# Gated cross-attention block followed by a routed mixture-of-experts feed-forward layer

A Trainium2 kernel in raw Bass, and a series of changes to it. Each change is traced through the code, then its result is given.

The scalar, vector and tensor engines walk the same `SLOTS` slots; 64 units of 128 tokens, in chunks of four, pass through peak scores, exponentiated scores, values and the output projection at the lags `LAG1`, `LAG2`, `LAGV` and `LAGO`. The tensor engine writes the PSUM buffers `m0`, `m1`, `m2`, `pv` and `sc`, the scalar and vector engines copy out of them, and the gpsimd engine spreads the softmax maxima into `MD` and scatters token records to DRAM. Groups of units are routed to experts in six steps (peak, lead, pick, count, place, gate) at the slots that `route_slots` gives (the last group in the second loop), and `whole_tiles` turns the counts into tiles. A second loop then runs the experts over `NT` tiles. Counting semaphores order the engines, and `link` makes the vector engine wait for its own instructions.

## The inputs

The reference program's inputs, by name, type and shape:

~~~text
x: float32 [128, 64, 128]
ctx_1024: float32 [128, 64, 128]
g_xattn: float32 [1]
g_ffn: float32 [1]
L0_xattn_W_q: float32 [128, 128]
L0_xattn_b_q: float32 [128]
L0_xattn_W_k: float32 [128, 128]
L0_xattn_b_k: float32 [128]
L0_xattn_W_v: float32 [128, 128]
L0_xattn_b_v: float32 [128]
L0_xattn_W_o: float32 [128, 128]
L0_xattn_b_o: float32 [128]
L0_ffn_w_red: float32 [128, 16]
L0_ffn_wg: float32 [8, 16]
L0_ffn_W1: float32 [8, 128, 256]
L0_ffn_b1: float32 [8, 256]
L0_ffn_W2: float32 [8, 256, 128]
L0_ffn_b2: float32 [8, 128]
~~~

## The kernel

This version passes the check below. Parts that the changes do not touch are left out, as marked.

~~~python
from contextlib import ExitStack
import concourse.bass as bass
from concourse import mybir
ALU = mybir.AluOpType
ACT = mybir.ActivationFunctionType
F32 = mybir.dt.float32
BF16 = mybir.dt.bfloat16
U32 = mybir.dt.uint32
I32 = mybir.dt.int32
AX_X = mybir.AxisListType.X
P = 128
D = 128
H = 16
DK = D // H
S = 64
B = 128
N = B * S
CU = 4
CT = CU * P
NC = N // CT
NU = N // P
RT = 4
HI = H // RT
EPS = 1e-5
ISC = float(DK) ** -0.5
NE = 8
GD = 16
HID = 256
HH = HID // P
NT = (N + NE * (P - 1)) // P
RW = D + 16
NX = NE + 1
DX = D + NX
R_MEAN, R_RSTD, R_GATE, R_ID = DX - 1, DX, DX + 1, DX + 2
ROWS = N + P
NB = 16
LAG1, LAG2, LAGV, LAGO = 3, 9, 10, 11
GROUPS = [(0, 12), (12, 24), (24, 36), (36, 44), (44, 52), (52, 56), (56, 60), (60, 64)]
LAST, LISTED = len(GROUPS) - 1, 3
EARLY = GROUPS[LISTED][1]
T1 = (EARLY * P - NE * (P - 1)) // P
T2 = NT - T1
SLOTS = NU + LAGO
def route_slots(g):
    r = GROUPS[g][1]
    if g <= LISTED:
        return r + 11, r + 12, r + 12, r + 13, r + 16, r + 17
    if g < LAST - 1:
        return r + 10, r + 11, r + 11, r + 12, r + 13, r + 13
    return r + 10, r + 10, r + 10, r + 11, r + 11, r + 12
def gated_block(nc, x, ctx_in, g_xattn, g_ffn, W_q, b_q, W_k, b_k, W_v, b_v, W_o, b_o, w_red, wg, W1, b1, W2, b2, out):
    es = ExitStack()
    with es:
        def sb(name, shape, dt=F32):
            return es.enter_context(nc.sbuf_tensor(name, shape, dt))
        def pb(name, shape, dt=F32):
            return es.enter_context(nc.psum_tensor(name, shape, dt))
        def sem(name):
            return es.enter_context(nc.semaphore(name))
        x_t = x.rearrange("(t two) s d -> (two s) t d", two=2)
        c_t = ctx_in.rearrange("(t two) s d -> (two s) t d", two=2)
        out_rows = out.rearrange("b s d -> (b s) d")
        records = nc.dram_tensor("records", [NE * ROWS + P, RW], F32, kind="Internal").ap()
        b2_parts = nc.dram_tensor("b2_parts", [3, NE * D], BF16, kind="Internal").ap()
        ident = sb("ident", [P, P])
        wq, wk = sb("wq", [P, D]), sb("wk", [P, D])
        wv = sb("wv", [P, 2, S])
        wqp, wkp = sb("wqp", [P, D]), sb("wkp", [P, D])
        brow, browp = sb("brow", [1, 2, D]), sb("browp", [1, 2, D])
        one, warm = sb("one", [1, 1]), sb("warm", [1, 1])
        b16 = sb("b16", [P, 2])
        bvc, bvb = sb("bvc", [P, 1]), sb("bvb", [P, D])
        bo, tgbo = sb("bo", [P, D]), sb("tgbo", [P, D])
        gx, tg, gf, tgf = (sb(n, [P, 1]) for n in ("gx", "tg", "gf", "tgf"))
        wox = sb("wox", [P, DX])
        wt = sb("wt", [P, 2, P])
        clog = sb("clog", [P, NX])
# ... lines 78 to 98 left out
        XR = sb("XR", [P, NU, RW])
        X = XR[:, :, 0:D]
        XC = [sb(f"XC{i}", [P, CU, D]) for i in range(3)]
        C = [sb(f"C{i}", [P, CU, D]) for i in range(2)]
# ... lines 103 to 116 left out
        V = [sb(f"V{i}", [P, CU, H, 32]) for i in range(3)]
        mx = [sb(f"mx{i}", [P, RT, P // RT]) for i in range(2)]
        mS = [sb(f"mS{i}", [P, P], BF16) for i in range(2)]
        MD = [sb(f"MD{i}", [P, 2, P], BF16) for i in range(2)]
        PT = [sb(f"PT{i}", [P, H, S]) for i in range(2)]
        TV = sb("TV", [P, 2 * CU, 32])
        rec = sb("rec", [P, 2 * CU, 2])
        NV = sb("NV", [P, 2 * CU, 2, DK])
        OT = [sb(f"OT{i}", [P, P]) for i in range(2)]
# ... lines 126 to 186 left out
        NQK, NWI, NWE = 4, 9, 1 + NE
        def pv_turn(k):
            return k - LAGV + 1
        def block_of(t, b):
            return slice(32 * t, 32 * t + 32), slice(S * b, S * b + S)
        def tokens(n, b):
            u = n % CU
            return slice(P * u + S * b, P * u + S * b + S)
# ... lines 195 to 200 left out
        def first_of_four(i):
            return (i if i < T1 else i - T1) % 4 == 0
        def four(i):
            return range(i, min(i + 4, T1 if i < T1 else NT))
        block = es.enter_context(nc.Block())
        @block.sync
        def _(sp):
            def load_x(c):
                sp.dma_start(XC[c % 3][:, :, :], x_t[:, CU * c:CU * c + CU]).then_inc(x_in[c % 3], 16)
            def load_c(c):
                sp.dma_start(C[c % 2][:, :, :], c_t[:, CU * c:CU * c + CU]).then_inc(c_in[c % 2], 16)
# ... lines 212 to 295 left out
            sp.wait_ge(blank_out, 16 * NE)
            sp.wait_ge(rec_late, 16 * (NU - EARLY))
            sp.wait_ge(row_ok, 2)
            for i in range(T1, NT):
# ... lines 300 to 303 left out
        def _(pool):
            nc.gpsimd.memset(one[:, :], 1.0).then_inc(one_ok, 1)
            nc.gpsimd.memset(mhalf[:, :], -0.5)
            nc.gpsimd.memset(ident[:, :], 0.0).then_inc(pstep, 1)
            pool.wait_ge(pstep, 1)
            nc.gpsimd.affine_select(out=ident[:, :], in_=ident[:, :], compare_op=ALU.not_equal, fill=1.0, base=0,
# ... lines 310 to 337 left out
            def gate_norm(c):
                pool.wait_ge(gsq_ok, CU * c + CU)
                if c >= 1:
                    pool.wait_ge(g_pay, c)
                nc.gpsimd.tensor_scalar(gve[:, :], gsq[c % 2][:, :], 1.0 / D, EPS, ALU.mult, ALU.add).then_inc(gve_ok, 1)
                pool.wait_ge(gve_ok, c + 1)
                nc.gpsimd.tensor_tensor(XR[:, CU * c:CU * c + CU, R_RSTD], gve[:, :], mhalf[:, :], ALU.pow).then_inc(g_pay, 1)
            def fold_bias(half):
                pool.wait_ge(w1_in, 16 * 2 * NE)
                r = slice(NE // 2 * half, NE // 2 * half + NE // 2)
                nc.gpsimd.tensor_tensor(w1[:, r, :], w1[:, r, :], w1l[:, r, :], ALU.subtract).then_inc(w1_ok, 1)
            def send(first, last):
                for u in range(first, last):
# ... lines 351 to 354 left out
                    nc.gpsimd.indirect_dma_start(out=records, out_offset=bass.IndirectOffsetOnAxis(ap=pos[:, u:u + 1], axis=0),
                                                 in_=XR[:, u, :], in_offset=None).then_inc(rec_out if u < EARLY else rec_late, 16)
            nc.gpsimd.memset(V[0][:, :, :, :], 0.0).then_inc(zero_p, 1)
            nc.gpsimd.memset(V[1][:, :, :, :], 0.0).then_inc(zero_p, 1)
# ... lines 359 to 366 left out
            def constants():
# ... lines 368 to 376 left out
                nc.gpsimd.iota(tile_i[:, :], pattern=[[1, T1]], base=0, channel_multiplier=0)
                nc.gpsimd.iota(pos[:, :].bitcast(I32), pattern=[[P, NU]], base=0, channel_multiplier=1).then_inc(pstep, 1)
                pool.wait_ge(pstep, 2)
                nc.gpsimd.affine_select(out=tri[:, :], in_=tri[:, :], compare_op=ALU.is_gt, fill=0.0, base=0,
# ... lines 381 to 387 left out
            def spread(c):
                pool.wait_ge(mS_ok, c + 1)
                if c == 0:
                    pool.wait_ge(imask_ok, 1)
                if c >= 2:
                    pool.wait_ge(s2_ps, CU * (c - 1))
                nc.gpsimd.tensor_tensor(MD[c % 2][:, :, :],
                                        mS[c % 2][:, :].rearrange("p (o t) -> p o t", o=1).to_broadcast([P, 2, P]),
                                        imask[:, :].rearrange("p (i o) -> p i o", o=1).to_broadcast([P, 2, P]),
                                        ALU.mult).then_inc(md_ok, 1)
            sent = 0
            for s in range(NC + 4):
# ... lines 400 to 423 left out
        def _(act):
# ... lines 425 to 431 left out
            def permuted(w, wp):
                nc.scalar.activation(wp[:, :].rearrange("p (t d i) -> p t d i", t=RT, d=DK),
                                     w[:, :].rearrange("p (t i d) -> p t d i", t=RT, d=DK), ACT.Copy).then_inc(perm_ok, 1)
            def permuted_biases():
                for i in range(2):
                    b_ = nc.scalar.activation(browp[:, i, :].rearrange("o (t d i) -> o t d i", t=RT, d=DK),
                                              brow[:, i, :].rearrange("o (t i d) -> o t d i", t=RT, d=DK), ACT.Copy)
                b_.then_inc(brow_ok, 1)
            permuted(wk, wkp)
            def bias_columns():
                act.wait_ge(bcol_ps, 1)
                nc.scalar.mul(b16[:, 0:1], m2[:, 0:1], ISC)
                nc.scalar.activation(b16[:, 1:2], m2[:, 1:2], ACT.Copy).then_inc(b16_ok, 1)
                act.wait_ge(b16_ok, 1)
                act.wait_ge(par_ok, 1)
                nc.scalar.activation(bkp[:, :], par[:, :], ACT.Copy, scale=b16[:, 1:2]).then_inc(bkp_ok, 1)
                act.wait_ge(bkp_ok, 1)
            def gate_exp(g):
                m = GROUPS[g][1] - GROUPS[g][0]
                act.wait_ge(diff_ok, g + 1)
                nc.scalar.activation(ey[:, 0:m, :], ex[:, 0:m, :], ACT.Exp).then_inc(ex_ok, 1)
            def gate_tanh(g):
                m = GROUPS[g][1] - GROUPS[g][0]
                act.wait_ge(diff_ok, g + 1)
                nc.scalar.activation(ey[:, 0:m, :], ex[:, 0:m, :], ACT.Tanh, scale=0.5).then_inc(ex_ok, 1)
            def squares(n):
                c, u = n // CU, n % CU
                act.wait_ge(x1_ok, n + 1)
                if n >= 1:
                    act.wait_ge(gsq_ok, n)
                if c >= 2 and u == 0:
                    act.wait_ge(g_pay, c - 1)
                nc.scalar.activation(dev2[:, :], X[:, n, :], ACT.Square, bias=XR[:, n, R_MEAN:R_MEAN + 1], scale=-1.0,
                                     accum_out=gsq[c % 2][:, u:u + 1]).then_inc(gsq_ok, 1)
            def reduced_weights():
                act.wait_ge(wgn_ps, 1)
                nc.scalar.activation(wredT[:, :], m2[0:GD, 0:P], ACT.Copy, accum_out=wmean[:, 0:1]).then_inc(wsum_ok, 1)
                act.wait_ge(wsum_ok, 1)
                nc.scalar.mul(wmean[:, 1:2], wmean[:, 0:1], -1.0 / D).then_inc(wsum_ok, 1)
                nc.scalar.activation(wgT[:, :], m2[0:GD, P:P + NE], ACT.Copy).then_inc(wgT_ok, 1)
                act.wait_ge(wsum_ok, 2)
                nc.scalar.activation(wredT[:, :], m2[0:GD, 0:P], ACT.Identity, bias=wmean[:, 1:2]).then_inc(wgT_ok, 1)
            def gate_weights_end():
                act.wait_ge(wc_ps, 1)
                nc.scalar.activation(wc[:, 0:NE], m2[:, 0:NE], ACT.Copy).then_inc(wc_ok, 1)
            def turned_weights():
                act.wait_ge(wt_ps, 1)
                nc.scalar.activation(wt[:, :, :].rearrange("p a c -> p (a c)"), pv[:, P:3 * P], ACT.Copy).then_inc(wt_ok, 1)
            def output_logits():
                act.wait_ge(woc_ps, 1)
                nc.scalar.activation(clog[:, :], pv[:, NX:2 * NX], ACT.Copy)
                nc.scalar.activation(wox[:, D:DX], pv[:, 0:NX], ACT.Copy).then_inc(wox_ok, 1)
            def turned_context(s):
                act.wait_ge(cT_ps, s + 1)
                if s >= 1:
                    act.wait_ge(v_ps, s)
                nc.scalar.activation(cT[:, :], m1[:, :], ACT.Copy).then_inc(cT_sb, 1)
            def keys(s):
                act.wait_ge(k_ps, s + 1)
                if s >= 1:
                    act.wait_ge(kd_in[(s - 1) % 2], 16 * HI * ((s - 1) // 2 + 1))
                nc.scalar.activation(kb[:, :], m1[:, :], ACT.Identity, bias=b16[:, 1:2]).then_inc(kb_ok, 1)
            def keys_turned(s):
                if s >= 3:
                    act.wait_ge(s2_ps, CU * (s - 2))
                for p in range(2):
                    i = nc.scalar.activation(kT[s % 3][:, :, :, p, :], m1[:, :].rearrange("r (u b k) -> r u b k", u=CU, b=2),
                                             ACT.Identity, bias=bkp[:, p:p + 1], scale=par[:, p:p + 1])
                i.then_inc(kT_ok, 1)
            def f_turned(k):
                act.wait_ge(f_tr, k + 1)
                if k >= 2:
                    act.wait_ge(f_h, k - 1)
                nc.scalar.activation(fxT[k % 2][:, :], sc[:, k % 2, 0:P], ACT.Copy).then_inc(f_xT, 1)
            def f_gelu(i):
                act.wait_ge(f_h, i + 1)
                if i >= 2:
                    act.wait_ge(f_o, i - 1)
                nc.scalar.activation(fgT[i % 2][:, :, :].rearrange("p m t -> p (m t)"), sc[:, 2 + i % 2, 0:HID],
                                     ACT.Gelu).then_inc(f_gT, 1)
            for k in range(SLOTS):
                s, j = k // CU, k % CU
                n = k - LAG2
                if 0 <= n < NU:
                    act.wait_ge(s2_ps, n + 1)
                    act.wait_ge(mxa_ok, min(k - LAG1 + 1, NU))
                    if n >= 2:
                        act.wait_ge(pv_ps, pv_turn(n - 2 + LAGV))
                    pt = PT[n % 2][:, :, :].rearrange("p (t i) q -> p t (i q)", t=RT)
                    nc.scalar.activation(pt[:, 0:2], sc[:, 0:2, 256:512], ACT.Exp)
                    act.wait_ge(mx_ok, min(k - LAG1 + 1, NU))
                    nc.scalar.activation(pt[:, 2:4], sc[:, 2:4, 256:512], ACT.Exp).then_inc(pt_ok, 1)
                if k == 7:
                    gate_weights_end()
                if k == 0:
                    turned_context(0)
                    permuted(wq, wqp)
                    permuted_biases()
                    bias_columns()
                    keys(0)
                if j == 0 and s < NC:
                    act.wait_ge(xT_ps, s + 1)
                    if s >= 2:
                        act.wait_ge(xw_ps, s - 1)
                    nc.scalar.activation(xT[s % 2][:, :], m0[:, :], ACT.Copy).then_inc(xT_sb, 1)
                if k == 0:
                    keys_turned(0)
                    act.wait_ge(w_in, 16 * NWI)
                    nc.scalar.activation(tg[:, :], gx[:, :], ACT.Tanh)
                    nc.scalar.activation(tgf[:, :], gf[:, :], ACT.Tanh).then_inc(tg_ok, 1)
                if j == 0 and 1 <= s < NC:
                    turned_context(s)
                if j == 1 and 1 <= s < NC:
                    keys(s)
                    keys_turned(s)
                if j == 2 and s < NC:
                    act.wait_ge(q_ps, s + 1)
                    if s >= 2:
                        act.wait_ge(s1_ps, CU * (s - 1))
                    nc.scalar.activation(qb[s % 2][:, :], m0[:, :], ACT.Identity, bias=b16[:, 0:1], scale=ISC).then_inc(qb_ok, 1)
                    if s >= 1:
                        act.wait_ge(qd_in[(s - 1) % 3], 16 * HI * ((s - 1) // 3 + 1))
                    nc.scalar.activation(Qf[:, :], m0[:, :], ACT.Identity, bias=b16[:, 0:1], scale=ISC).then_inc(qf_ok, 1)
                if j == 3 and s < NC:
                    act.wait_ge(v_ps, s + 1)
                    if s < 3:
                        act.wait_ge(zero_p, s + 1)
                    else:
                        act.wait_ge(pv_ps, pv_turn(CU * (s - 3) + CU - 1 + LAGV))
                    for p in range(2):
                        r = slice(S * p, S * p + S)
                        i = nc.scalar.activation(V[s % 3][r, :, :, DK * p:DK * p + DK].rearrange("p u h d -> p (u h) d"),
                                                 m1[r, :].rearrange("p (a d) -> p a d", d=DK), ACT.Copy)
                    i.then_inc(v_ok, 1)
                if j == 3 and 1 <= s < NC + 1:
                    act.wait_ge(xw_ps, s)
                    act.wait_ge(mT_ps, s)
                    if s >= 3:
                        act.wait_ge(md_ok, s - 2)
                    nc.scalar.activation(mS[(s - 1) % 2][:, :], m2[:, 0:P], ACT.Copy, scale=-1.0).then_inc(mS_ok, 1)
                    if s >= 2:
                        act.wait_ge(xwt_ps, s - 1)
                    nc.scalar.activation(xwT[:, :], m2[:, P:2 * P], ACT.Copy).then_inc(xwT_ok, 1)
                if k == 5:
                    reduced_weights()
                if k == 6:
                    turned_weights()
                if k == 9:
                    output_logits()
                if k - LAGO - 1 >= 0:
                    squares(k - LAGO - 1)
                if k in gate_at:
                    gate_exp(gate_at[k])
                if k == SLOTS - 3:
                    nc.scalar.activation(warm[:, :], one[:, :], ACT.Gelu)
                if k >= SLOTS - 2:
                    f_turned(k - SLOTS + 2)
                if k == SLOTS - 1:
                    f_gelu(0)
            for k in range(2, NT + 1):
                if k < NT:
                    f_turned(k)
                if k == 2:
                    squares(NU - 1)
                f_gelu(k - 1)
                if k == 7:
                    gate_tanh(LAST)
        @block.vector
        def _(dve):
            vc = [0]
            def link(i):
                vc[0] += 1
                i.then_inc(chain, 1)
                dve.wait_ge(chain, vc[0])
            link(nc.vector.memset(hsel[:, :], 0.0))
# ... lines 607 to 609 left out
            dve.wait_ge(ident_ok, 1)
            nc.vector.tensor_reduce(par[:, :], ident[:, :].rearrange("p (a l) -> p l a", l=2), AX_X, ALU.add).then_inc(par_ok, 1)
            nc.vector.memset(mx[0][:, :, :], 0.0)
            nc.vector.memset(mx[1][:, :, :], 0.0)
            nc.vector.memset(nrm[:, 3:4], 0.5)
            nc.vector.memset(wc[:, NX:32], 0.0)
# ... lines 616 to 619 left out
            def stat(n):
                c, u = n // CU, n % CU
                if u == 0:
                    dve.wait_ge(x_in[c % 3], 16 * (c // 3 + 1))
                if c >= 1:
                    dve.wait_ge(mv_ok, n - CU + 1)
                nc.vector.bn_stats(st[:, u, :], XC[c % 3][:, u, :]).then_inc(st_ok, 1)
# ... lines 627 to 662 left out
            def bias_row():
                dve.wait_ge(bvo_ps, 1)
                link(nc.vector.tensor_tensor(tgbo[:, :], m2[:, 128:128 + D], bo[:, :], ALU.add))
                dve.wait_ge(tg_ok, 1)
                link(nc.vector.tensor_scalar(tgbo[:, :], tgbo[:, :], tg[:, 0:1], None, ALU.mult))
                link(nc.vector.tensor_reduce(bmean[:, 0:1], tgbo[:, :], AX_X, ALU.add))
                nc.vector.tensor_scalar_mul(bmean[:, 1:2], bmean[:, 0:1], 1.0 / D).then_inc(tgbo_ok, 1)
# ... lines 670 to 682 left out
            def v_sums(i):
                dve.wait_ge(hsel_ok, 1)
                dve.wait_ge(zero_p, i + 1)
                nc.vector.tensor_copy(V[i][:, :, :, 2 * DK:2 * DK + 2].rearrange("p u h r -> p (u h) r"),
                                      hsel[:, :].rearrange("p (o l) -> p o l", o=1).to_broadcast([P, CU * H, 2])
                                      ).then_inc(vden_ok, 1)
            def gate_weights():
                dve.wait_ge(nrm_ok, 2)
                link(nc.vector.tensor_scalar_max(nrm[:, 2:3], nrm[:, 1:2], 1e-4))
                link(nc.vector.reciprocal(nrm[:, 0:1], nrm[:, 2:3]))
                nc.vector.tensor_scalar(wgn[:, :], wgs[:, :], nrm[:, 0:1], None, ALU.mult).then_inc(wgn_ok, 1)
            def x_logits(c):
                dve.wait_ge(xwt_ps, c + 1)
                dve.wait_ge(mS_ok, c + 1)
                dve.wait_ge(std_ok, c + 1)
                nc.vector.tensor_tensor(XR[:, CU * c:CU * c + CU, D:D + NE],
                                        m2[:, 2 * P:3 * P].rearrange("p (u r) -> p u r", u=CU)[:, :, 0:NE],
                                        std[c % 3][:, :].rearrange("p (u o) -> p u o", o=1).to_broadcast([P, CU, NE]),
                                        ALU.mult).then_inc(lgx_ok, 1)
            def split_biases():
                dve.wait_ge(we_in, 16)
                link(nc.vector.tensor_copy(bhl[:, 0, :], bw[:, :]))
                link(nc.vector.tensor_tensor(br[:, 0, :], bw[:, :], bhl[:, 0, :], ALU.subtract))
                link(nc.vector.tensor_copy(bhl[:, 1, :], br[:, 0, :]))
                link(nc.vector.tensor_tensor(br[:, 1, :], br[:, 0, :], bhl[:, 1, :], ALU.subtract))
                nc.vector.tensor_copy(bhl[:, 2, :], br[:, 1, :]).then_inc(bhl_ok, 1)
            def wide(ap, m):
                return ap.rearrange("p (u o) -> p u o", o=1).to_broadcast([P, m, NE])
            def per_expert(ap, m):
                return ap.rearrange("p (o e) -> p o e", o=1).to_broadcast([P, m, NE])
            def route_peak(g):
                f, l = GROUPS[g]
                m = l - f
                e_, c_ = ex[:, 0:m, :], col[:, :, 0:m]
                dve.wait_ge(x1_ok, l)
                link(nc.vector.tensor_tensor(e_, XR[:, f:l, D:D + NE], per_expert(clog[:, 0:NE], m), ALU.add))
                nc.vector.tensor_reduce(c_[:, 0], e_, AX_X, ALU.max).then_inc(peak_ok, 1)
            def route_lead(g):
                m = GROUPS[g][1] - GROUPS[g][0]
                e_, k_, c_ = ex[:, 0:m, :], ky[:, 0:m, :], col[:, :, 0:m]
                dve.wait_ge(peak_ok, g + 1)
                link(nc.vector.tensor_tensor(e_, e_, wide(c_[:, 0], m), ALU.subtract))
                nc.vector.scalar_tensor_tensor(out=k_, in0=e_, scalar=0.0, in1=per_expert(rank[:, :], m), op0=ALU.is_equal,
                                               op1=ALU.mult).then_inc(lead_ok, 1)
            def route_pick(g):
                f, l = GROUPS[g]
                m = l - f
                k_, c_ = ky[:, 0:m, :], col[:, :, 0:m]
                dve.wait_ge(lead_ok, g + 1)
                link(nc.vector.tensor_reduce(c_[:, 1], k_, AX_X, ALU.max))
                nc.vector.tensor_tensor(oh[:, f:l, :], k_, wide(c_[:, 1], m), ALU.is_equal).then_inc(oh_ok, 1)
            def route_count(g, counts):
                m = GROUPS[g][1] - GROUPS[g][0]
                start = base[g - 1] if g else ebase
                dve.wait_ge(cnt_ps, g + 1)
                nc.vector.tensor_tensor(base[g][:, :], counts[:, m * NE:(m + 1) * NE], start[:, :], ALU.add)
                nc.vector.tensor_tensor(ky[:, 0:m, :], counts[:, 0:m * NE].rearrange("p (u e) -> p u e", e=NE),
                                        per_expert(start[:, :], m), ALU.add).then_inc(cnt_rd, 1)
            def route_place(g):
                f, l = GROUPS[g]
                m = l - f
                e_, k_ = ex[:, 0:m, :], ky[:, 0:m, :]
                dve.wait_ge(cnt_rd, g + 1)
                link(nc.vector.tensor_tensor(k_, k_, oh[:, f:l, :], ALU.mult))
                with nc.allow_low_precision("whole numbers"):
                    nc.vector.tensor_reduce(pos[:, f:l], k_, AX_X, ALU.add).then_inc(pos_ok, 1)
                dve.wait_ge(g_pay, l // CU)
                nc.vector.tensor_tensor(e_, e_, XR[:, f:l, R_RSTD:R_RSTD + 1].to_broadcast([P, m, NE]), ALU.mult).then_inc(diff_ok, 1)
# ... lines 751 to 763 left out
            def running(a, b):
                w = 1
                while w < NE:
                    nc.vector.tensor_copy(tl[:, b, 0:w], tl[:, a, 0:w])
                    link(nc.vector.tensor_tensor(tl[:, b, w:NE], tl[:, a, w:NE], tl[:, a, 0:NE - w], ALU.add))
                    a, b, w = b, a, 2 * w
                return a
            def whole(ap, up):
                link(nc.vector.tensor_single_scalar(ti[:, 1, :], ap, 7, ALU.arith_shift_right))
                link(nc.vector.tensor_copy(tl[:, up, :], ti[:, 1, :]))
# ... lines 774 to 780 left out
            def tile_rows(first, count, jumps, shift):
# ... lines 782 to 784 left out
                link(nc.vector.tensor_scalar(rowf[:, 0:count], tile_no[:, 0:count], float(P), shift, ALU.mult, ALU.add))
                dve.wait_ge(eid_ok, 1 if first == 0 else 2)
                link(nc.vector.tensor_reduce(rsum[:, 0:count], cm, AX_X, ALU.add))
                link(nc.vector.tensor_tensor(rowf[:, 0:count], rowf[:, 0:count], rsum[:, 0:count], ALU.add))
                nc.vector.tensor_scalar_min(row[:, first:first + count], rowf[:, 0:count], float(NE * ROWS)).then_inc(row_ok, 1)
            def whole_tiles(part):
                if part == 0:
                    dve.wait_ge(const_ok, 1)
                    dve.wait_ge(cnt_rd, LISTED + 1)
                    link(nc.vector.tensor_tensor(ti[:, 0, :], base[LISTED][:, :], ebase[:, :], ALU.subtract))
                    whole(ti[:, 0, :], 0)
                if part == 1:
                    link(nc.vector.tensor_copy(tl[:, 1, :], tl[:, 0, :]))
                    running(1, 2)
                if part == 2:
                    nc.vector.memset(edge[:, 0:1], 0.0)
                    link(nc.vector.tensor_scalar_min(edge[:, 1:NE + 1], tl[:, 2, :], float(T1)))
                    link(nc.vector.tensor_scalar(tl[:, 4, :], tl[:, 0, :], float(-P), float(ROWS), ALU.mult, ALU.add))
                    link(nc.vector.tensor_tensor(tl[:, 5, :], edge[:, 1:NE + 1], edge[:, 0:NE], ALU.subtract))
                if part == 3:
                    tile_experts(0, T1, tl[:, 2, :])
                if part == 4:
                    tile_rows(0, T1, tl[:, 4, :], 0.0)
            def rest_tiles(part):
                if part == 0:
                    link(nc.vector.tensor_tensor(ti[:, 0, :], base[LAST][:, :], ebase[:, :], ALU.subtract))
# ... lines 811 to 837 left out
            def f_weights(i):
                if first_of_four(i):
                    dve.wait_ge(eid_ok, 1 if i < T1 else 2)
                    e_of.update(zip(four(i), nc.values_load_multi_w_load_instructions(
                        eid[0:1, four(i).start:four(i).stop], (mybir.EngineType.DVE,), min_val=0, max_val=NE - 1,
# ... lines 843 to 849 left out
            for k in range(SLOTS):
                s, j = k // CU, k % CU
                n = k - LAG1
                if 0 <= n < NU:
                    c, u = n // CU, n % CU
                    dve.wait_ge(s1_ps, n + 1)
                    if c >= 2 and u == 0:
                        dve.wait_ge(mT_ps, c - 1)
                    for t, done in ((0, mxa_ok), (2, mx_ok)):
                        nc.vector.tensor_reduce(mx[c % 2][:, t:t + 2, HI * u:HI * u + HI],
# ... lines 860 to 865 left out
                n = k - LAGO
                if 0 <= n < NU:
                    dve.wait_ge(pv_ps, pv_turn(k))
                    dve.wait_ge(xb_ok, n // CU + 1)
                    dve.wait_ge(lgx_ok, n // CU + 1)
                    nc.vector.scalar_tensor_tensor(out=XR[:, n, 0:DX], in0=pv[:, 2 * P:2 * P + DX], scalar=tg[:, 0:1], in1=XR[:, n, 0:DX],
                                                   op0=ALU.mult, op1=ALU.add).then_inc(x1_ok, 1)
                n = k - LAGV
                if 0 <= n < NU:
                    dve.wait_ge(tv_ok, n + 1)
                    nc.vector.reciprocal(rec[:, :, :], TV[:, :, 2 * DK:2 * DK + 2]).then_inc(rec_ok, 1)
                if 2 * CU <= k + 6 < NU:
                    stat_sum(k + 6)
                if 0 <= n < NU:
                    dve.wait_ge(rec_ok, n + 1)
                    nc.vector.tensor_tensor(NV[:, :, :, :], TV[:, :, 0:2 * DK].rearrange("p a (l d) -> p a l d", l=2),
                                            rec[:, :, :].rearrange("p a (l o) -> p a l o", o=1).to_broadcast([P, 2 * CU, 2, DK]),
                                            ALU.mult).then_inc(nv_ok, 1)
                if 2 * CU <= k + 7 < NU:
                    stat(k + 7)
                if 0 <= n < NU:
                    dve.wait_ge(nv_ok, n + 1)
                    nc.vector.transpose(OT[n % 2][:, :], NV[:, :, :, :].rearrange("p a l d -> p (a l d)")).then_inc(ot_ok, 1)
                if j == 1 and 2 <= s < NC + 2:
                    x_logits(s - 2)
                if k == 1:
                    gate_weights()
                    make_masks()
                if k == 2:
                    bias_row()
                if 5 <= k < 7:
                    i = nc.vector.memset(Qd[2][:, k - 5, :], 0.0)
                    if k == 6:
                        i.then_inc(zero_v, 1)
                if k == 10:
                    split_biases()
                if k in (3, 4, 7):
                    v_sums((3, 4, 7).index(k))
                if k in gate_done_at:
                    route_gate(gate_done_at[k])
                if k in peak_at:
                    route_peak(peak_at[k])
                if k in lead_at:
                    route_lead(lead_at[k])
                if k in pick_at:
                    route_pick(pick_at[k])
                if k in count_at:
                    route_count(count_at[k], m0)
                if k in place_at:
                    route_place(place_at[k])
                listed = route_slots(LISTED)[3]
                for part, at in enumerate((listed, listed + 1, listed + 9, listed + 10, listed + 11)):
                    if k == at:
                        whole_tiles(part)
                if k in (SLOTS - 4, SLOTS - 3):
                    f_weights(k - SLOTS + 4)
                if k >= SLOTS - 3:
                    f_norm(k - SLOTS + 3)
            def f_end(i):
                q = i % NB
                dve.wait_ge(f_o, i + 1)
                if i >= NB:
                    dve.wait_ge(scat[q], 16 * (i // NB))
                nc.vector.scalar_tensor_tensor(out=fo[q][:, :], in0=(m0, m1)[i % 2][:, 0:D], scalar=rr[q][:, R_GATE:R_GATE + 1],
                                               in1=rr[q][:, 0:D], op0=ALU.mult, op1=ALU.add).then_inc(f_out, 1)
            for k in range(2, NT + 2):
                if k == 6:
                    route_count(LAST, last_count)
                if k + 1 < NT:
                    f_norm(k + 1)
                if k == 2:
                    route_peak(LAST)
                    route_lead(LAST)
                if k == 3:
                    route_pick(LAST)
                if k == 7:
                    route_place(LAST)
                if k == 9:
                    route_gate(LAST)
# ... lines 945 to 948 left out
                f_end(k - 2)
        @block.tensor
        def _(pe):
            def setup_attention():
                pe.wait_ge(brow_ok, 1)
                pe.wait_ge(pstep, 1)
                for g in range(2):
                    i = nc.tensor.matmul(m2[:, g:g + 1], browp[0:1, g, :], one[0:1, 0:1], start=True, stop=True)
                i.then_inc(bcol_ps, 1)
            def setup_out():
                pe.wait_ge(bvb_ok, 1)
                pe.wait_ge(b16_ok, 1)
                nc.tensor.matmul(m2[:, 128:128 + D], bvb[:, :], wox[:, 0:D], start=True, stop=True).then_inc(bvo_ps, 1)
            def setup_gate():
                pe.wait_ge(w_in, 16 * NWI)
                pe.wait_ge(tgbo_ok, 1)
                nc.tensor.transpose(m2[0:GD, 0:P], wred[:, :], ident[:, :])
                pe.wait_ge(wgn_ok, 1)
                nc.tensor.transpose(m2[0:GD, P:P + NE], wgn[:, :], ident[0:NE, 0:NE]).then_inc(wgn_ps, 1)
            def setup_turn():
                nc.tensor.transpose(pv[:, P:2 * P], wox[:, 0:D], ident[:, :])
                nc.tensor.transpose(pv[:, 2 * P:3 * P], tgbo[:, :], ident[:, :]).then_inc(wt_ps, 1)
            def setup_logits():
                pe.wait_ge(wt_ok, 1)
# ... lines 973 to 977 left out
            def setup_gate_end():
                pe.wait_ge(wgT_ok, 2)
                nc.tensor.matmul(m2[:, 0:NE], wredT[:, :], wgT[:, :], start=True, stop=True).then_inc(wc_ps, 1)
            def scores2(n):
                c, u = n // CU, n % CU
# ... lines 983 to 1004 left out
            def peaks(k):
                n = k - LAG1
                if 0 <= n < NU:
# ... lines 1008 to 1011 left out
                    if n:
                        pe.wait_ge(mx_ok, n)
                    scores1(n)
            def scores(k):
                n = k - LAG2
                if 0 <= n < NU:
                    c = n // CU
                    if n % CU == 0:
                        pe.wait_ge(md_ok, c + 1)
                        pe.wait_ge(kT_ok, c + 1)
                        pe.wait_ge(qd_in[c % 3], 16 * HI * (c // 3 + 1))
# ... lines 1023 to 1025 left out
                    else:
                        pe.wait_ge(pt_ok, n)
                    pe.wait_ge(mx_ok, min(k - LAG1, NU))
                    scores2(n)
            def count(g, o):
# ... lines 1031 to 1040 left out
            def values(k):
# ... lines 1042 to 1045 left out
                if no >= 1:
                    pe.wait_ge(x1_ok, min(no, NU))
                last = None
                if 0 <= n < NU:
# ... lines 1050 to 1064 left out
                if 0 <= no < NU:
                    pe.wait_ge(ot_ok, no + 1)
                    last = nc.tensor.matmul(pv[:, 2 * P:2 * P + DX], OT[no % 2][:, :], wox[:, :], start=True, stop=True,
                                            skip_group_check=True)
                if last is not None:
                    last.then_inc(pv_ps, 1)
            def x_logits(c):
                pe.wait_ge(xT_sb, c + 1)
                pe.wait_ge(wc_ok, 1)
                if c >= 1:
                    pe.wait_ge(lgx_ok, c)
                for u in range(CU):
                    i = nc.tensor.matmul(m2[32 * u:32 * u + 32, P:2 * P], wc[:, :], xT[c % 2][:, P * u:P * u + P],
                                         start=True, stop=True, skip_group_check=True)
                i.then_inc(xw_ps, 1)
            def context(s):
                pe.wait_ge(c_in[s % 2], 16 * (s // 2 + 1))
                if s >= 1:
                    pe.wait_ge(v_ok, s)
                for u in range(CU):
                    i = nc.tensor.transpose(m1[:, P * u:P * u + P], C[s % 2][:, u, :], ident[:, :])
                i.then_inc(cT_ps, 1)
            def keys(s):
                pe.wait_ge(cT_sb, s + 1)
                if s == 0:
                    pe.wait_ge(perm_ok, 1)
                nc.tensor.matmul(m1[:, :], wkp[:, :], cT[:, :], start=True, stop=True).then_inc(k_ps, 1)
            def f_rows(k):
                pe.wait_ge(f_xn, k + 1)
                nc.tensor.transpose(sc[:, k % 2, 0:P], fx[k % 2][:, :], ident[:, :]).then_inc(f_tr, 1)
            def f_hidden(k):
                p = k % 2
                pe.wait_ge(f_xT, k + 1)
                pe.wait_ge(f_w, k + 1)
                for m in range(HH):
                    i = nc.tensor.matmul(sc[:, 2 + p, P * m:P * m + P],
                                         w1s[p][:, P * m:P * m + P],
                                         fxT[p][:, :], start=True, stop=True, skip_group_check=True)
                i.then_inc(f_h, 1)
            pe.wait_ge(ident_ok, 1)
            for k in range(SLOTS):
                s, j = k // CU, k % CU
                scores(k)
                peaks(k)
                if k == SLOTS - 1:
                    f_hidden(0)
                    f_rows(1)
                values(k)
                if k == SLOTS - 2:
                    f_rows(0)
                if j == 3 and 1 <= s < NC + 1:
                    x_logits(s - 1)
                    pe.wait_ge(mx_ok, CU * s)
                    nc.tensor.transpose(m2[:, 0:P], mx[(s - 1) % 2][:, :, :].rearrange("p t r -> p (t r)"),
                                        ident[:, :]).then_inc(mT_ps, 1)
                if j == 0 and s < NC:
                    if s == 0:
                        context(0)
                        keys(0)
                        setup_attention()
                    pe.wait_ge(xn_ok, s + 1)
                    if s >= 1:
                        pe.wait_ge(qf_ok, s)
                    for u in range(CU):
                        i = nc.tensor.transpose(m0[:, P * u:P * u + P], xn[:, u, :], ident[:, :])
                    i.then_inc(xT_ps, 1)
                    if s >= 1:
                        context(s)
                if j == 0 and 2 <= s < NC + 2:
                    pe.wait_ge(xwT_ok, s - 1)
                    nc.tensor.transpose(m2[:, 2 * P:3 * P], xwT[:, :], ident[:, :]).then_inc(xwt_ps, 1)
                if j == 1 and 1 <= s < NC:
                    keys(s)
                if j == 2 and s < NC:
                    pe.wait_ge(xT_sb, s + 1)
                    if s == 0:
                        pe.wait_ge(perm_ok, 2)
                    if k - 1 in count_at:
                        pe.wait_ge(cnt_rd, count_at[k - 1] + 1)
                    nc.tensor.matmul(m0[:, :], wqp[:, :], xT[s % 2][:, :], start=True, stop=True).then_inc(q_ps, 1)
                if j == 3 and s < NC:
                    pe.wait_ge(kb_ok, s + 1)
                    pe.wait_ge(kT_ok, s + 1)
                    for u in range(CU):
                        for b in range(2):
                            for p in range(2):
                                i = nc.tensor.matmul(m1[S * p:S * p + S, D * u + S * b:D * u + S * b + S],
                                                     cT[:, P * u + S * b:P * u + S * b + S], wv[:, p, :], start=True, stop=True,
                                                     skip_group_check=True)
                    i.then_inc(v_ps, 1)
                if k == 2:
                    setup_out()
                if k == 4:
                    setup_gate()
                if k == 5:
                    setup_turn()
                if k == 6:
                    setup_gate_end()
                if k == 8:
                    setup_logits()
                if k in count_at:
                    pe.wait_ge(xT_sb, min(s + 1, NC))
                    pe.wait_ge(qf_ok, min(s, NC))
                    count(count_at[k], m0)
            pe.wait_ge(eid_ok, 1)
# ... lines 1170 to 1172 left out
            def f_expert(k):
                e_of[k] = nc.values_load(eid[0:1, k:k + 1], (mybir.EngineType.PE,), min_val=0, max_val=NE - 1,
                                         skip_runtime_bounds_check_because="a count of experts, cut at the last one")
            def f_back(k):
                p = k % 2
# ... lines 1178 to 1181 left out
                o = (m0, m1)[p][:, 0:D]
                nc.tensor.matmul(o, pick[:, :], b2s[:, bass.ds(e, 1), :].rearrange("p o c -> p (o c)"),
                                 start=True, stop=False, skip_group_check=True)
                for m in range(HH):
# ... lines 1186 to 1205 left out
_INS = ["x", "ctx_1024", "g_xattn", "g_ffn", "L0_xattn_W_q", "L0_xattn_b_q", "L0_xattn_W_k", "L0_xattn_b_k",
        "L0_xattn_W_v", "L0_xattn_b_v", "L0_xattn_W_o", "L0_xattn_b_o", "L0_ffn_w_red", "L0_ffn_wg",
        "L0_ffn_W1", "L0_ffn_b1", "L0_ffn_W2", "L0_ffn_b2"]
def kernel(**inputs):
# ... lines 1210 to 1215 left out
    for name in _INS:
        a = _np.ascontiguousarray(inputs[name])
        arrays[f"in_{name}"] = a
        args.append(nc.dram_tensor(f"in_{name}", a.shape, _mybir.dt.from_np(a.dtype), kind="ExternalInput").ap())
    args.append(nc.dram_tensor("out_0", (B, S, D), F32, kind="ExternalOutput").ap())
# ... lines 1221 to 1224 left out
~~~

## The check

Each version is built for the chip and then run in the instruction-level simulator with its race detector on. The run must end, and the outputs must be finite and agree with the reference within bounds. A version can fail by a data race (a PSUM bank conflict among them), a semaphore race, a deadlock, NaN or inf, wrong values, a read of memory that it has not written, or a refusal by the build. The simulator fills memory that was never written with NaN and refuses most reads of bytes that still belong to an earlier tile.

## Change 1, to the kernel above

~~~diff
--- before.py
+++ after.py
@@ -914,7 +914,7 @@
                 if k in place_at:
                     route_place(place_at[k])
                 listed = route_slots(LISTED)[3]
-                for part, at in enumerate((listed, listed + 1, listed + 9, listed + 10, listed + 11)):
+                for part, at in enumerate((listed, listed + 1, listed + 5, listed + 6, listed + 7)):
                     if k == at:
                         whole_tiles(part)
                 if k in (SLOTS - 4, SLOTS - 3):
@@ -1133,6 +1133,9 @@
                 if j == 0 and 2 <= s < NC + 2:
                     pe.wait_ge(xwT_ok, s - 1)
                     nc.tensor.transpose(m2[:, 2 * P:3 * P], xwT[:, :], ident[:, :]).then_inc(xwt_ps, 1)
+                    pe.wait_ge(mx_ok, CU * (s - 1))
+                    nc.tensor.transpose(m2[:, 0:P], mx[s % 2][:, :, :].rearrange("p t r -> p (t r)"),
+                                        ident[:, :]).then_inc(mT_ps, 1)
                 if j == 1 and 1 <= s < NC:
                     keys(s)
                 if j == 2 and s < NC:
~~~

The change runs the last three parts of `whole_tiles` four slots earlier and adds a second transpose of `mx` into `m2[:, 0:P]`, with its own `mT_ps` increment, at `j == 0`. Two things are to be checked: whether every `mT_ps` count awaited stands for the transpose whose operand or result is then touched, and whether `tl`, `edge` and `eid` are ready and free at the earlier slots.

`mT_ps` now rises at `j == 3` for `s` = 1 to 16 and at `j == 0` for `s` = 2 to 17. The scalar engine still waits `act.wait_ge(mT_ps, s)` before copying `m2[:, 0:P]`. Up to `s` = 15 its `act.wait_ge(v_ps, s + 1)` in the same slot also covers the `j == 3` transpose: the `V` matmuls are issued after it, and the Trainium skill's TensorE page says matmuls complete in program order.

At `s` = 16, slot 67, `s < NC` is false and that cover is gone. `mT_ps` already stands at 15 + 15 = 30, so the wait for 16 passes at once. `xw_ps` 16 comes from `x_logits(15)`, just ahead of the transpose. The scalar engine can read `m2[:, 0:P]` while the tensor engine writes those columns of the bank.

At the other place, `running(1, 2)` leaves its sums in `tl[:, 2, :]` at slot 58, before the new slots 62 to 64. The printed routing steps name neither `tl` nor `edge`, so the collision in `m2` decides.

Verdict: it fails with a data race.

Result: the version failed with a data race.

~~~text
PsumBankConflict: PSUM bank conflict (core 0): Activation READ(m2) and the earlier PE WRITE(m2) both use PSUM bank 7, partitions 0-31, and nothing orders them: the earlier instruction is PE instruction #2798 and engine Activation is only synchronized with PE instructions through #2797. Two engines may not access one 2048-byte PSUM bank within the same 32-partition quadrant at the same time, reads included and whether or not their bytes overlap (here partitions 0-127 on PE and 0-127 on Activation): the bank is one single-ported RAM per partition and the hardware does not arbitrate. On trn2 the NEFF runs to completion and NRT reports TRAINIUM_NC_ERROR_TYPE_PSUM_COLLISION (NRT_EXEC_COMPLETED_WITH_ERR, code 1004), a colliding read can return corrupted data and a colliding Activation or DVE write is mostly dropped; measured for every pairing of a PE write, an Activation read or write and a DVE read or write in one block, clean across quadrants and across banks. Order the two with a semaphore wait, or put them on different banks. (neuron-cc's scheduler fences such pairs, in a pass concourse does not run; Tile serializes the accesses to each PSUM bank.)
[cut]
~~~

## Change 2, to the kernel above

~~~diff
--- before.py
+++ after.py
@@ -34,7 +34,7 @@
 R_MEAN, R_RSTD, R_GATE, R_ID = DX - 1, DX, DX + 1, DX + 2
 ROWS = N + P
 NB = 16
-LAG1, LAG2, LAGV, LAGO = 3, 9, 10, 11
+LAG1, LAG2, LAGV, LAGO = 4, 10, 11, 12
 GROUPS = [(0, 12), (12, 24), (24, 36), (36, 44), (44, 52), (52, 56), (56, 60), (60, 64)]
 LAST, LISTED = len(GROUPS) - 1, 3
 EARLY = GROUPS[LISTED][1]
@@ -44,10 +44,10 @@
 def route_slots(g):
     r = GROUPS[g][1]
     if g <= LISTED:
-        return r + 11, r + 12, r + 12, r + 13, r + 16, r + 17
+        return r + 12, r + 13, r + 14, r + 17, r + 18, r + (19 if g < LISTED else 18)
     if g < LAST - 1:
-        return r + 10, r + 11, r + 11, r + 12, r + 13, r + 13
-    return r + 10, r + 10, r + 10, r + 11, r + 11, r + 12
+        return r + 11, r + 12, r + 12, r + 13, r + 14, r + 14
+    return r + 11, r + 11, r + 11, r + 12, r + 12, r + 13
 def gated_block(nc, x, ctx_in, g_xattn, g_ffn, W_q, b_q, W_k, b_k, W_v, b_v, W_o, b_o, w_red, wg, W1, b1, W2, b2, out):
     es = ExitStack()
     with es:
@@ -563,12 +563,13 @@
                         i = nc.scalar.activation(V[s % 3][r, :, :, DK * p:DK * p + DK].rearrange("p u h d -> p (u h) d"),
                                                  m1[r, :].rearrange("p (a d) -> p a d", d=DK), ACT.Copy)
                     i.then_inc(v_ok, 1)
+                if j == 0 and 2 <= s < NC + 2:
+                    act.wait_ge(mT_ps, s - 1)
+                    if s >= 4:
+                        act.wait_ge(md_ok, s - 3)
+                    nc.scalar.activation(mS[s % 2][:, :], m2[:, 0:P], ACT.Copy, scale=-1.0).then_inc(mS_ok, 1)
                 if j == 3 and 1 <= s < NC + 1:
                     act.wait_ge(xw_ps, s)
-                    act.wait_ge(mT_ps, s)
-                    if s >= 3:
-                        act.wait_ge(md_ok, s - 2)
-                    nc.scalar.activation(mS[(s - 1) % 2][:, :], m2[:, 0:P], ACT.Copy, scale=-1.0).then_inc(mS_ok, 1)
                     if s >= 2:
                         act.wait_ge(xwt_ps, s - 1)
                     nc.scalar.activation(xwT[:, :], m2[:, P:2 * P], ACT.Copy).then_inc(xwT_ok, 1)
@@ -914,7 +915,7 @@
                 if k in place_at:
                     route_place(place_at[k])
                 listed = route_slots(LISTED)[3]
-                for part, at in enumerate((listed, listed + 1, listed + 9, listed + 10, listed + 11)):
+                for part, at in enumerate((listed, listed + 1, listed + 5, listed + 6, listed + 7)):
                     if k == at:
                         whole_tiles(part)
                 if k in (SLOTS - 4, SLOTS - 3):
@@ -1114,9 +1115,6 @@
                     f_rows(0)
                 if j == 3 and 1 <= s < NC + 1:
                     x_logits(s - 1)
-                    pe.wait_ge(mx_ok, CU * s)
-                    nc.tensor.transpose(m2[:, 0:P], mx[(s - 1) % 2][:, :, :].rearrange("p t r -> p (t r)"),
-                                        ident[:, :]).then_inc(mT_ps, 1)
                 if j == 0 and s < NC:
                     if s == 0:
                         context(0)
@@ -1133,6 +1131,9 @@
                 if j == 0 and 2 <= s < NC + 2:
                     pe.wait_ge(xwT_ok, s - 1)
                     nc.tensor.transpose(m2[:, 2 * P:3 * P], xwT[:, :], ident[:, :]).then_inc(xwt_ps, 1)
+                    pe.wait_ge(mx_ok, CU * (s - 1))
+                    nc.tensor.transpose(m2[:, 0:P], mx[s % 2][:, :, :].rearrange("p t r -> p (t r)"),
+                                        ident[:, :]).then_inc(mT_ps, 1)
                 if j == 1 and 1 <= s < NC:
                     keys(s)
                 if j == 2 and s < NC:
~~~

The change lengthens all four lags by one slot, shifts the routing and `whole_tiles` slots, and moves the `mx` transpose and the `mS` copy to `j == 0` of the next step. Two things are to be checked: whether `mT_ps`, `mS_ok` and `md_ok` still order every use of `mx`, `m2` and `MD`, and whether `kT`, `V`, `PT` and `OT` outlast their readers at the longer lags.

Chunk c fills `mx[c % 2]` in slots 4c+4 to 4c+7. The one transpose, at `s` = c+2, waits for `mx_ok` 4(c+1) and raises `mT_ps` to c+1. The `mS` copy waits for that count and for `md_ok` c-1; the refill of `mx[c % 2]` waits for `mT_ps` c-1. In `m2`, `xwT_ok` holds back both transposes, the vector engine's `x_logits(c)` waits for `mS_ok` c+1, and the next tensor write waits for `lgx_ok`. The bank has one user at a time. `spread` waits for `s2_ps` 4(c-1) before reusing `MD`.

`keys_turned(s)` waits for `s2_ps` 4(s-2), the count that the `Exp` ahead of it in slot 4s+1 already awaits. `V` waits for `pv_ps` 4s-8, raised in slot 4s+2, one slot earlier. `PT[n % 2]` waits for the values turn of unit n-2. The write of `OT[n % 2]` follows a `pv_ps` wait that covers the matmul reading unit n-1, hence n-2. The gate slots 55, 62, 66 and 70 each precede the next group's peak by one slot, as 61, 65 and 69 do in the kernel above, and the counts of groups 0 to 3 still fall at `j` equal to 1.

Verdict: it passes the check.

Result: the version passed the check.

## Change 3, on top of change 2

~~~diff
--- before.py
+++ after.py
@@ -577,7 +577,7 @@
                     reduced_weights()
                 if k == 6:
                     turned_weights()
-                if k == 9:
+                if k == 10:
                     output_logits()
                 if k - LAGO - 1 >= 0:
                     squares(k - LAGO - 1)
@@ -1115,6 +1115,9 @@
                     f_rows(0)
                 if j == 3 and 1 <= s < NC + 1:
                     x_logits(s - 1)
+                    pe.wait_ge(mx_ok, CU * s)
+                    nc.tensor.transpose(m2[:, 0:P], mx[(s - 1) % 2][:, :, :].rearrange("p t r -> p (t r)"),
+                                        ident[:, :]).then_inc(mT_ps, 1)
                 if j == 0 and s < NC:
                     if s == 0:
                         context(0)
~~~

The change moves `output_logits` from slot 9 to slot 10 and adds a transpose of `mx` into `m2[:, 0:P]`, incrementing `mT_ps`, at `j == 3` beside the one at `j == 0`. Two things are to be checked: whether `output_logits` has read `pv` before `values` overwrites those columns, and whether each `mT_ps` count that the scalar and vector engines await stands for the transpose they depend on.

`output_logits` reads `pv[:, 0:NX]` and `pv[:, NX:2 * NX]` in slot 10. `values` has its first unit at `k` = `LAGV` = 11, so in slot order the copy still comes first. This place does not decide.

`mT_ps` now rises at `j == 3` and again at `j == 0`. The vector engine's wait before refilling `mx` is covered by `s1_ps`, raised after both transposes of that chunk. The scalar engine's wait is not covered. In slot 7 the added transpose of `mx[0]` makes `mT_ps` 1. In slot 8 the copy of `m2[:, 0:P]` waits `act.wait_ge(mT_ps, s - 1)`, which is 1 and already met. Its last tensor-engine count is `cT_ps` 3 from `context(2)`, which stands before the `xwT` and `mx` transposes of that slot. Both write the bank of `m2`, the second in the very columns being read, and nothing orders them against the copy.

Slot 67 holds a second fault: no `v_ps` wait stands there, so the `xwT` copy awaits `xw_ps` 16 and the older `xwt_ps` 15, neither of which covers the added transpose into `m2`. Slot 8 comes first.

Verdict: it fails with a data race.

Result: the version failed with a data race.

~~~text
PsumBankConflict: PSUM bank conflict (core 0): Activation READ(m2) and the earlier PE WRITE(m2) both use PSUM bank 7, partitions 0-31, and nothing orders them: the earlier instruction is PE instruction #115 and engine Activation is only synchronized with PE instructions through #113. Two engines may not access one 2048-byte PSUM bank within the same 32-partition quadrant at the same time, reads included and whether or not their bytes overlap (here partitions 0-127 on PE and 0-127 on Activation): the bank is one single-ported RAM per partition and the hardware does not arbitrate. On trn2 the NEFF runs to completion and NRT reports TRAINIUM_NC_ERROR_TYPE_PSUM_COLLISION (NRT_EXEC_COMPLETED_WITH_ERR, code 1004), a colliding read can return corrupted data and a colliding Activation or DVE write is mostly dropped; measured for every pairing of a PE write, an Activation read or write and a DVE read or write in one block, clean across quadrants and across banks. Order the two with a semaphore wait, or put them on different banks. (neuron-cc's scheduler fences such pairs, in a pass concourse does not run; Tile serializes the accesses to each PSUM bank.)
[cut]
~~~
